# A change to a kernel

A Trainium2 kernel in raw Bass. Each change is traced through the code before it is run; then its result is given, and at the end why.

## The inputs

From the reference program:

~~~python
kernel_name = 'mk_recurrent_d1_jaxref_r8_9edaf7'
_drawn_inputs = setup_inputs
def setup_inputs(seed: int=0):
    np.random.seed(seed)
    _w = jnp.asarray
    def _L0_attn_setup():
        import jax, jax.numpy as jnp
        import numpy as np
        import math
        B, S, D = (1, 256, 512)
        H, KV, HD = (32, 8, 128)
        GROUPS = H // KV
        SYS_LEN, IMG_LEN = (35, 72)
        ENH, SUP = (1.5, 0.5)
        ROPE_BASE = 10000.0
        def _rope_cos_sin(seq_len, dtype):
            inv_freq = 1.0 / ROPE_BASE ** (jnp.arange(0, HD, 2, dtype=jnp.float32) / HD)
            pos = jnp.arange(seq_len, dtype=jnp.float32)
            freqs = pos[:, None] * inv_freq[None, :]
            emb = jnp.concatenate([freqs, freqs], axis=-1)
            return (jnp.cos(emb).astype(dtype), jnp.sin(emb).astype(dtype))
        def _rotate_half(x):
            x1, x2 = (x[..., :HD // 2], x[..., HD // 2:])
            return jnp.concatenate([-x2, x1], axis=-1)
        key = jax.random.key(seed)
        ks = jax.random.split(key, 5)
        scale = 0.02
        return {'hidden_states': jax.random.normal(ks[0], (B, S, D), dtype=jnp.float32), 'wq': jax.random.normal(ks[1], (H * HD, D), dtype=jnp.float32) * scale, 'wk': jax.random.normal(ks[2], (KV * HD, D), dtype=jnp.float32) * scale, 'wv': jax.random.normal(ks[3], (KV * HD, D), dtype=jnp.float32) * scale, 'wo': jax.random.normal(ks[4], (D, H * HD), dtype=jnp.float32) * scale}
    _L0_attn_in = _L0_attn_setup()
    def _L0_ffn_setup():
        import jax, jax.numpy as jnp
        import numpy as np
        LORA_SCALE = 16.0 / jnp.sqrt(16.0)
        TOP_K = 2
        key = jax.random.key(seed)
        k1, k2, k3, k4 = jax.random.split(key, 4)
        B_, S, D, O, E, R = (4, 256, 512, 512, 4, 16)
        x = jax.random.normal(k1, (B_, S, D), dtype=jnp.float32)
        router_w = jax.random.normal(k2, (E, D), dtype=jnp.float32) * 0.02
        A = jax.random.normal(k3, (E, R, D), dtype=jnp.float32) * 0.02
        B = jax.random.normal(k4, (O,), dtype=jnp.float32)
        B = jax.random.normal(k4, (E, O, R), dtype=jnp.float32) * 0.02
        return {'x': x, 'router_w': router_w, 'A': A, 'B': B}
    _L0_ffn_in = _L0_ffn_setup()
    _d = {'L0_attn_hidden_states': _L0_attn_in['hidden_states'], 'L0_attn_wq': _L0_attn_in['wq'], 'L0_attn_wk': _L0_attn_in['wk'], 'L0_attn_wv': _L0_attn_in['wv'], 'L0_attn_wo': _L0_attn_in['wo'], 'L0_ffn_router_w': _L0_ffn_in['router_w'], 'L0_ffn_A': _L0_ffn_in['A'], 'L0_ffn_B': _L0_ffn_in['B']}
    _x0 = _d['L0_attn_hidden_states']
    _d['L0_attn_hidden_states'] = jax.random.normal(jax.random.fold_in(jax.random.key(seed), 1), (8, 256, 512), dtype=_x0.dtype)
    del _x0
    return _d
def setup_inputs(seed=0):
    import zlib
    import numpy as np
    out = dict(_drawn_inputs(seed))
    spreads = {}
    factors = {'L0_attn_wq': 8.0,
     'L0_attn_wk': 8.0,
     'L0_attn_wv': 8.0,
     'L0_attn_wo': 8.0,
     'L0_ffn_router_w': 8.0,
     'L0_ffn_A': 8.0,
     'L0_ffn_B': 8.0}
    for name, (base, spread) in spreads.items():
        noise = np.random.default_rng([zlib.crc32(name.encode()), seed]).standard_normal(out[name].shape)
        drawn = base * np.exp(spread * noise) if base else spread * noise
        out[name] = jnp.asarray(drawn.astype(out[name].dtype))
    for name, factor in factors.items():
        out[name] = (out[name] * factor).astype(out[name].dtype)
    return out
~~~

## The kernel

This version passes the check below. Parts that the changes do not touch are left out, as marked.

~~~python
from contextlib import ExitStack
import numpy as np
import concourse.bass as bass
from concourse import mybir
F32 = mybir.dt.float32
F32R = mybir.dt.float32r
ALU = mybir.AluOpType
ACT = mybir.ActivationFunctionType
AX = mybir.AxisListType
P = 128
BATCHES, SEQ, DM = 8, 256, 512
HEADS, KV_HEADS, HD = 32, 8, 128
GROUP = HEADS // KV_HEADS
EXPERTS, RANK = 4, 16
# ... lines 15 to 18 left out
TOKENS = BATCHES * SEQ
TILES = TOKENS // P
BLOCK = 2 * SEQ
BLOCKS = TOKENS // BLOCK
BLOCK_TILES = BLOCK // P
# ... lines 24 to 28 left out
WK, WQ, WV, WO = 0, 1, 5, 6
CHUNKS = 10
AR = EXPERTS * RANK + EXPERTS
ER = EXPERTS * RANK
T_COSQ, T_SINQ, T_COSK, T_SINK, T_MASK, T_RATIO, T_IDENT = 0, 256, 512, 768, 1024, 1280, 1408
T_COLS = 1536
K, H0, H1, H2, H3 = range(5)
KINDS = ["k", "h0", "h1", "h2", "h3"]
BUF = {K: 0, H0: 1, H1: 1, H2: 0, H3: 1}
V = 5
WRITTEN = 8
FINAL = UNITS - BLOCKS
LAST = UNITS - 1
# ... lines 42 to 44 left out
def build(nc, x, w_seq, a_r, b_t, tables, out):
# ... lines 46 to 49 left out
    with ctx:
        def sb(name, shape, dt=F32, scope=ctx):
            return scope.enter_context(nc.sbuf_tensor(name, shape, dt))
        def pb(name, shape):
            return ctx.enter_context(nc.psum_tensor(name, shape, F32))
        def sem(name):
            return ctx.enter_context(nc.semaphore(name))
# ... lines 57 to 59 left out
        x_sb = sb("x_sb", [P, TILES, DM], F32, x_scope)
# ... lines 61 to 76 left out
        b_raw = sb("b_raw", [P, DM])
# ... lines 78 to 82 left out
        w_hi = sb("w_hi", [P, CHUNKS, 512], F32R)
# ... lines 84 to 88 left out
        v_hi = sb("v_hi", [P, BLOCK_TILES, HD], F32R)
        v_lo = sb("v_lo", [P, BLOCK_TILES, HD], F32R)
# ... lines 91 to 94 left out
        v_T = sb("v_T", [P, BLOCK])
        tab = sb("tab", [P, T_COLS])
        raw = sb("raw", [P, 2, 512])
        row_min = sb("row_min", [P, 2, 4])
        row_sum = sb("row_sum", [P, 4])
        row_inv = sb("row_inv", [P, 4])
        zero = sb("zero", [P, 1])
# ... lines 102 to 107 stand in the diff
        pT_hi = sb("pT_hi", [P, 2, ROWS], F32R)
        pT_lo = sb("pT_lo", [P, 2, ROWS], F32R)
        ident = tab[:, T_IDENT:T_IDENT + P]
        bank_a = pb("bank_a", [P, 512])
        bank_b = pb("bank_b", [P, 512])
        pair = [pb("pair0", [P, 2, 512]), pb("pair1", [P, 2, 512])]
        pv_ps = pb("pv_ps", [P, 512])
# ... lines 115 to 124 stand in the diff
        land_in = [sem(f"land_in{c}") for c in range(len(landing))]
        ar_in = sem("ar_in")
        b_in = sem("b_in")
        bhi_done = sem("bhi_done")
        blo_done = sem("blo_done")
        gmhi_done = sem("gmhi_done")
        stat_done = sem("stat_done")
        aggr_done = sem("aggr_done")
# ... lines 133 to 138 stand in the diff
        xlo_done = sem("xlo_done")
        arhi_done = sem("arhi_done")
        ar_done = sem("ar_done")
        gate_step = sem("gate_step")
# ... lines 143 to 150 left out
        whi_done = sem("whi_done")
        zero_done = sem("zero_done")
        w_ready = [sem(f"w_ready{c}") for c in range(CHUNKS)]
# ... lines 154 to 161 left out
        vT_done = sem("vT_done")
        vhi_done = sem("vhi_done")
        v_ready = sem("v_ready")
# ... lines 165 to 178 left out
        o_done = sem("o_done")
# ... lines 180 to 184 left out
        X_FIRST = 2 * BLOCK_TILES
# ... lines 186 to 196 left out
        for what, _ in steps[len(places):]:
# ... lines 198 to 210 left out
        def wait_side(eng, uses):
            if uses > SIDE_X:
                eng.wait_ge(side_out, uses - SIDE_X)
            elif uses:
                eng.wait_ge(xlo_done, X_FIRST + uses)
# ... lines 216 to 218 left out
        block = ctx.enter_context(nc.Block())
        def is_unit(u, n):
            return isinstance(u, int) and u == n
        def value(eng, v):
            return v if isinstance(v, int) else eng.snap(v)
        def slots(eng, u):
            return {c: value(eng, 4 * u + c) for c in range(-3, 8)}
        def units(eng, u):
            return [value(eng, u + c) if c else u for c in range(4)]
        @block.sync
# ... lines 229 to 240 stand in the diff
            def load_chunk(g, c):
                before = (c - 2) % CHUNKS
                sp.wait_ge(w_ready[before], value(sp, g + 1 if c >= 2 else g))
                sp.dma_start(raw[:, c % 2, :], w_seq[value(sp, g * CHUNKS + c), :, :]).then_inc(raw_in[c % 2], 16)
# ... lines 245 to 253 left out
            for r in range(2):
                sp.wait_ge(gate_out[r], 16 * TILES // 2)
            def load_xg(t, s):
                for dst, src in zip(xg[s], (x_t, g_dram)):
                    sp.dma_start(dst, src[t, :, :]).then_inc(xg_in[s], 16)
# ... lines 259 to 277 left out
            sp.wait_ge(out_done, 16 * TILES)
        @block.gpsimd
        def _(pool):
# ... lines 281 to 284 left out
            def inverse_std(b, t=None):
                s = slice(BLOCK_TILES * b, BLOCK_TILES * (b + 1)) if t is None else slice(t, t + 1)
                n = BLOCK_TILES if t is None else 1
                pool.wait_ge(vareps_done, BLOCK_TILES + b if t is None else t + 1)
                nc.gpsimd.tensor_tensor(rstd[:, s], meanvar[:, s, 1], minus_half[:, 0:n], ALU.pow).then_inc(rstd_done, 1)
            def split(g, c):
                r = c % 2
                pool.wait_ge(raw_in[r], value(pool, 16 * (CHUNKS // 2 * g + c // 2 - 2)))
                nc.gpsimd.tensor_tensor(w_hi[:, c, :], raw[:, r, :], zero[:, 0:1].to_broadcast([P, 512]),
                                        ALU.add).then_inc(whi_done, 1)
                pool.wait_ge(whi_done, value(pool, CHUNKS * g + c + 1))
# ... lines 296 to 307 stand in the diff
            def add_residual(t, s):
# ... lines 309 to 347 stand in the diff
                    if c2 is not None:
                        sin_product(H1, c2)
                        sin_product(H2, c2)
                    if g_next is None and i > 0:
# ... lines 352 to 355 left out
                    if i == 2 and g_next is not None:
                        pool.wait_ge(proj_done[H2], old)
                        split(g_next, WQ + 2)
                        pool.wait_ge(proj_done[H3], old)
# ... lines 360 to 362 left out
                    if i == 1 and g_next is not None:
                        pool.wait_ge(proj_done[K], old)
                        split(g_next, WK)
                        pool.wait_ge(proj_done[H0], old)
                        split(g_next, WQ)
                    if c3 is not None:
                        sin_product(K, c3)
                        sin_product(H0, c3)
                    if i == 2 and g_next is not None:
                        pool.wait_ge(proj_done[V], old)
                        split(g_next, WV)
                    if g_next is None:
# ... lines 375 to 380 stand in the diff
            add_residual(TILES - 3, 1)
        def three_pass(dst, w, x0):
            for c in range(DC):
                for n, (a, xs) in enumerate(((0, xT_hi), (0, xT_lo), (1, xT_hi))):
                    mm = nc.tensor.matmul(dst, w(a, c), xs[:, c, bass.ds(x0, BLOCK)], start=(c == 0 and n == 0),
                                          stop=(c == DC - 1 and n == 2))
            return mm
        def turn_x(t, bank):
            nc.tensor.wait_ge(norm_done, t + 1)
            for c in range(DC):
                mm = nc.tensor.transpose(bank[:, c * P:(c + 1) * P], x_sb[:, t, c * P:(c + 1) * P], ident)
            mm.then_inc(xpose_done, 1)
        def pe_side(u, j, p):
# ... lines 394 to 400 left out
            tiles = max(0, 4 * u - 1)
# ... lines 402 to 404 left out
            t0 = BLOCK_TILES * i
# ... lines 406 to 409 left out
            elif what == "ar":
# ... lines 411 to 413 left out
                three_pass(o_ps[0:AR, :], lambda w, c: (ar_hi, ar_lo)[w][:, c, :], BLOCK * i).then_inc(side_ps, 1)
            elif what == "mt":
                for t in range(BLOCK_TILES):
                    mm = nc.tensor.transpose(o_ps[:, AR * t:AR * (t + 1)], mid_T[:, t * P:(t + 1) * P],
                                             ident[0:AR, 0:AR])
                mm.then_inc(side_ps, 1)
            elif what == "gt":
# ... lines 421 to 423 left out
                for t in range(BLOCK_TILES):
                    mm = nc.tensor.transpose(o_ps[0:ER, t * P:(t + 1) * P], mid[:, t0 + t, 0:ER], ident)
                mm.then_inc(side_ps, 1)
            else:
                t = i % BLOCK_TILES
                nc.tensor.matmul(o_ps[:, :], gm_T[:, t * P:(t + 1) * P], b_hi[:, :], start=True, stop=False)
                nc.tensor.matmul(o_ps[:, :], gm_T[0:ER, t * P:(t + 1) * P], b_lo, start=False, stop=True)\
                    .then_inc(side_ps, 1)
        def project(kind, bank, chunk, x0, weights):
# ... lines 433 to 441 stand in the diff
            k0, k1 = slice(SEQ * b, SEQ * b + P), slice(SEQ * b, SEQ * b + SEQ)
            late = slice(SEQ * b + P, SEQ * b + SEQ)
            for h in range(2):
                head = 2 * hp + h
# ... lines 446 to 448 left out
                for n, (a, k) in enumerate(((q_hi, k_hi), (q_hi, k_lo), (q_lo, k_hi))):
                    mm = nc.tensor.matmul(ps[:, h, 2 * P:], a[:, head, late], k[:, k1], start=(n == 0), stop=(n == 2))
            mm.then_inc(scores_done, 1)
        def turn_probs(j):
            ps = pair[j % 2]
            for h in range(2):
                for s in range(ROWS // P):
                    mm = nc.tensor.transpose(ps[:, h, s * P:(s + 1) * P], probs[:, j % 2, h, s * P:(s + 1) * P], ident)
            mm.then_inc(pT_ps, 1)
        def prob_value(j):
# ... lines 459 to 462 left out
            for i, (dst, v, kb, p, c) in enumerate(parts):
                mm = nc.tensor.matmul(dst, v[:, 2 * b + kb, :], p[:, :, c:c + (P if kb else SEQ)], start=(i == 0), stop=(i == 5))
            mm.then_inc(pv_done, 1)
        def output_heads(b, t, bank, heads):
            rows = slice(SEQ * b + P * t, SEQ * b + P * (t + 1))
            for h in heads:
                for i, (a, w) in enumerate(((attn_hi, w_hi), (attn_hi, w_lo), (attn_lo, w_hi))):
                    mm = nc.tensor.matmul(bank, a[:, h, rows], w[:, WO + h, :], start=(h == 0 and i == 0),
                                          stop=(h == GROUP - 1 and i == 2))
            return mm
        def bank_free(kind, count):
            nc.tensor.wait_ge(cos_done[kind], count)
# ... lines 475 to 479 left out
        def output_tile(b, t, attn, before, weights=None, uses=0):
# ... lines 481 to 489 left out
        def pe_unit(u):
            pe = nc.tensor
            first, last, ahead = is_unit(u, 0), is_unit(u, LAST), not (is_unit(u, LAST) or is_unit(u, LAST - 1))
# ... lines 493 to 564 left out
            if not last:
                if ahead:
                    bank_free(K, c3)
                else:
                    pe.wait_ge(vT_done, c2)
                turn_v()
            if not last:
                bank_free(*((H0, c3) if ahead else (H3, c2)))
# ... lines 573 to 615 stand in the diff
            pe_unit(LAST - 1)
            pe_unit(LAST)
            n = 4 * UNITS
            for t in range(2):
                output_heads(1, t, pair[0][:, t, :], range(0, 2))
            pe.wait_ge(attn_ready, n)
            for t in range(2):
                output_heads(1, t, pair[0][:, t, :], range(2, GROUP)).then_inc(o_done, 1)
        def x_high(t, bank):
            nc.scalar.wait_ge(xpose_done, t + 1)
            nc.scalar.activation(xT_hi[:, :, t * P:(t + 1) * P], bank.rearrange("p (c t) -> p c t", c=DC),
                                 ACT.Copy).then_inc(xhi_done, 1)
# ... lines 628 to 630 left out
        def act_side(u, j, p):
# ... lines 632 to 660 left out
        def swap_halves(kind, bank, count, before, before_count):
            act = nc.scalar
            act.wait_ge(proj_done[kind], count)
            if before is not None:
                act.wait_ge(sum_done[before], before_count)
            r = rot[:, BUF[kind], :]
            half = HD // 2
            nc.scalar.activation(r[0:half, :], bank[half:HD, :], ACT.Copy)
            nc.scalar.activation(r[half:HD, :], bank[0:half, :], ACT.Copy).then_inc(rot_done[kind], 1)
        def q_high(kind, count, used):
            act = nc.scalar
            act.wait_ge(sum_done[kind], count)
            if used is not None:
                act.wait_ge(scores_done, used)
            nc.scalar.activation(q_hi[:, kind - H0, :], cosx[:, BUF[kind], :], ACT.Copy).then_inc(qhi_done[kind], 1)
        def k_high(count, used):
            act = nc.scalar
            act.wait_ge(sum_done[K], count)
# ... lines 679 to 696 stand in the diff
            nc.scalar.activation(probs[:, j % 2, :, 0:P], pair[j % 2][:, :, P:2 * P], ACT.Copy).then_inc(hilo_done, 1)
        def exponents(j, done):
            act = nc.scalar
            act.wait_ge(masked_done, done)
            for h in range(2):
                for qt in range(2):
                    s = probs[:, j % 2, h, P * qt:P * qt + P * (qt + 1)]
                    i = 2 * h + qt
                    a = nc.scalar.activation(s, s, ACT.Exp, bias=row_min[:, j % 2, i:i + 1], scale=-1.0,
                                             accum_out=row_sum[:, i:i + 1])
            a.then_inc(exp_done, 1)
        def normalise_rows(j, done):
            act = nc.scalar
            act.wait_ge(inv_done, done)
            for h in range(2):
                for qt in range(2):
                    s = probs[:, j % 2, h, P * qt:P * qt + P * (qt + 1)]
                    i = 2 * h + qt
                    a = nc.scalar.activation(s, s, ACT.Copy, scale=row_inv[:, i:i + 1])
            a.then_inc(probs_ready, 1)
        def rows_high(j, done, before):
            act = nc.scalar
            act.wait_ge(pT_ps, done)
            if before is not None:
                act.wait_ge(pv_done, before)
            nc.scalar.activation(pT_hi[:, :, :], pair[j % 2][:, :, 0:ROWS], ACT.Copy).then_inc(pThi_done, 1)
        def attn_high(j, done, old):
            act = nc.scalar
            act.wait_ge(pv_done, done)
            if old is not None:
                act.wait_ge(o_done, old)
            nc.scalar.activation(attn_hi[:, 2 * (j % 2):2 * (j % 2) + 2, SEQ * (j // 2):SEQ * (j // 2 + 1)],
                                 pv_ps[:, :].rearrange("p (h q) -> p h q", h=2), ACT.Copy).then_inc(attnhi_done, 1)
        def act_unit(u):
            first, last, ahead = is_unit(u, 0), is_unit(u, LAST), not (is_unit(u, LAST) or is_unit(u, LAST - 1))
# ... lines 732 to 779 left out
            if not last:
                exponents(0, n4[5])
                low_scores(1, n4[6])
                normalise_rows(0, n4[5])
            attn_high(3, n4[4], None if first else n4[0])
# ... lines 785 to 825 stand in the diff
            low_scores(1, 2)
# ... lines 827 to 833 stand in the diff
            act_unit(LAST)
        def statistics(tiles, count):
            dve = nc.vector
            for t in tiles:
                ins = nc.vector.bn_stats(stats[:, t % BLOCK_TILES, :], x_sb[:, t, :])
            ins.then_inc(stat_done, 1)
            dve.wait_ge(stat_done, count)
            for t in tiles:
                ins = nc.vector.bn_aggr(meanvar[:, t, :], stats[:, t % BLOCK_TILES, :])
            ins.then_inc(aggr_done, 1)
# ... lines 844 to 859 stand in the diff
            nc.vector.tensor_tensor(xT_lo[:, :, s], bank.rearrange("p (c t) -> p c t", c=DC),
                                    xT_hi[:, :, s].bitcast(F32), ALU.subtract).then_inc(xlo_done, 1)
        def split_ar():
            dve = nc.vector
# ... lines 864 to 872 left out
        def dve_side(u, j, p):
# ... lines 874 to 902 left out
        def route_choose():
# ... lines 904 to 925 left out
            tt(gate[:, :, :], logits, wide(gmax[:, :]), ALU.subtract).then_inc(gate_shift, 1)
        def route_weigh():
# ... lines 928 to 934 left out
            for e in range(EXPERTS):
                m = mid[:, :, RANK * e:RANK * (e + 1)]
                ins = tt(m, m, gate[:, :, e].unsqueeze(2).to_broadcast([P, TILES, RANK]), ALU.mult)
            ins.then_inc(gm_done, 1)
        def cos_product(kind, bank, count, old=None, old_count=None):
# ... lines 940 to 945 stand in the diff
                                    tab[:, s:s + SEQ].unsqueeze(1).to_broadcast([P, 2, SEQ]),
                                    ALU.mult).then_inc(cos_done[kind], 1)
        def rotate(kind, count):
            nc.vector.wait_ge(sin_done[kind], count)
            nc.vector.wait_ge(cos_done[kind], count)
            dst = k_full[:, :] if kind == K else cosx[:, BUF[kind], :]
            nc.vector.tensor_tensor(dst, cosx[:, BUF[kind], :], rot[:, BUF[kind], :], ALU.add)\
                .then_inc(sum_done[kind], 1)
        def q_low(kind, count):
            nc.vector.wait_ge(qhi_done[kind], count)
            h = kind - H0
            nc.vector.tensor_tensor(q_lo[:, h, :], cosx[:, BUF[kind], :], q_hi[:, h, :].bitcast(F32), ALU.subtract)\
                .then_inc(q_ready[kind], 1)
# ... lines 959 to 967 stand in the diff
            s = (slice(None), slice(2 * (j % 2), 2 * (j % 2) + 2), slice(SEQ * (j // 2), SEQ * (j // 2 + 1)))
            nc.vector.tensor_tensor(attn_lo[s], pv_ps[:, :].rearrange("p (h q) -> p h q", h=2),
                                    attn_hi[s].bitcast(F32), ALU.subtract).then_inc(attn_ready, 1)
        def rows_low(j, done):
            nc.vector.wait_ge(pThi_done, done)
            nc.vector.tensor_tensor(pT_lo[:, :, :], pair[j % 2][:, :, 0:ROWS], pT_hi[:, :, :].bitcast(F32),
                                    ALU.subtract).then_inc(pT_ready, 1)
        def mask_rows(j, done):
# ... lines 976 to 995 left out
        def row_inverse(done):
            nc.vector.wait_ge(exp_done, done)
            nc.vector.reciprocal(row_inv[:, :], row_sum[:, :]).then_inc(inv_done, 1)
        def add_tile(tile, done, start=False, final=None, bank=None, xg_set=None, tail=False):
# ... lines 1000 to 1009 left out
            dve.wait_ge(xg_in[xg_set], value(dve, 32 * (final // 2 + 1)) if xg_set < 2 else 32)
            nc.vector.tensor_tensor(y, y, xg[xg_set][1], ALU.mult).then_inc(y_gated, 1)
# ... lines 1012 to 1015 left out
        def dve_unit(u):
            first, last, ahead = is_unit(u, 0), is_unit(u, LAST), not (is_unit(u, LAST) or is_unit(u, LAST - 1))
# ... lines 1018 to 1020 left out
            def tile_in(b, t):
                k = 2 * b + t
                back = 4 if b else 0
                final = 4 * (u - FINAL) + k - back if closing and not (u == FINAL and b) else None
                add_tile(value(nc.vector, (4 * u + k - back + TILES) % TILES), value(nc.vector, 4 * u + k + 1 - back),
                         start=isinstance(u, int) and u - b < BLOCKS, final=final, bank=(o_ps, bank_b)[t][:, :], xg_set=t)
# ... lines 1027 to 1041 stand in the diff
            row_inverse(n4[3])
            if not last:
# ... lines 1044 to 1051 stand in the diff
                cos_product(H2, bank_b, c2)
            dve_side(u, 1, 2)
            if not last:
                q_low(H1, c2)
# ... lines 1056 to 1089 left out
            attn_low(3, n4[4])
            tile_in(0, 1)
            if ahead:
                rotate(H0, c3)
# ... lines 1094 to 1142 stand in the diff
                dve_unit(u)
            n = 4 * UNITS
            for i in range(2):
                t = TILES - 2 + i
                add_tile(t, n - 1 + i, final=t, bank=pair[0][:, i, :], xg_set=2 * i, tail=True)
def kernel(**inputs):
# ... lines 1149 to 1154 left out
    w_seq = np.ascontiguousarray(np.concatenate(
# ... lines 1156 to 1160 left out
    b_t = np.ascontiguousarray(np.asarray(inputs["L0_ffn_B"]).transpose(0, 2, 1).reshape(EXPERTS * RANK, DM))
# ... lines 1162 to 1171 left out
    tables = np.concatenate([cos, sin, cos * fold, sin * fold, mask, ratio, np.eye(P)], axis=1).astype(f32)
# ... lines 1173 to 1180 left out
~~~

## The check

Each version is built for the chip and then run in the instruction-level simulator with its race detector on. The run must end, and the outputs must be finite and agree with the reference within bounds. A version can fail by a data race, a semaphore race, a deadlock, NaN or inf, wrong values, a read of memory that it has not written, or a refusal by the build. The simulator fills memory that was never written with NaN and refuses most reads of bytes that still belong to an earlier tile. The race detector takes semaphore waits and drains, with what follows from them, as order. Queue order serves between TensorE's matmuls and transposes, except in the row-tile case below; on another engine it does not order a compute instruction's write after an earlier compute instruction's read, whatever the distance. It also counts as data races, when nothing orders them, two engines on one PSUM bank and 32-partition quadrant, reads included; two matmuls from different row tiles of one tiling mode into one bank and quadrant; and two Pool instructions in which different Q7 cores both read or both write the same 16 partitions, the cores being counted from each operand's start partition. A wait on an engine's compute instruction covers its earlier compute instructions. Most reads of SBUF or PSUM bytes last written under another tensor's name are refused, padding included.

## Change 1, to the kernel above

~~~diff
--- before.py
+++ after.py
@@ -102,6 +102,7 @@
         stats = sb("stats", [P, BLOCK_TILES, 6])
         meanvar = sb("meanvar", [P, TILES, 2])
         rstd = sb("rstd", [P, TILES])
+        shift = sb("shift", [P, TILES])
         minus_half = sb("minus_half", [P, BLOCK_TILES])
         attn_hi = sb("attn_hi", [P, GROUP, BLOCK], F32R)
         attn_lo = sb("attn_lo", [P, GROUP, BLOCK], F32R)
@@ -115,10 +116,13 @@
         o_ps = pb("o_ps", [P, 512])
         probs_flat = probs[:, :, :, :].rearrange("p i h k -> p (i h k)")
         landing = [raw[:, 0, :], raw[:, 1, :], v_T[:, :]] + [probs_flat[:, 512 * i:512 * (i + 1)] for i in range(3)]
-        first_banks = [pair[0][:, 0, :], pair[0][:, 1, :], pair[1][:, 0, :], pair[1][:, 1, :],
-                       pair[1][:, 0, :], pair[1][:, 1, :], pv_ps[:, :], o_ps[:, :]]
+        first_banks = [pair[0][:, 0, :], pair[0][:, 1, :], pair[1][:, 0, :], pair[1][:, 1, :]] + \
+                      [pair[0][:, 0, :], pair[0][:, 1, :]] * 2
+        FIRST_V, FIRST_H3 = pair[1][:, 0, :], pair[1][:, 1, :]
+        FIRST = (WK, WQ, WQ + 1, WQ + 2, WV, WQ + 3)
         mid_flat = mid[:, :, :].rearrange("p t r -> p (t r)")
         xg = [(mid_flat[:, 0:DM], mid_flat[:, DM:2 * DM]), (raw[:, 0, :], raw[:, 1, :]), (rot[:, 0, :], cosx[:, 0, :])]
+        ident_in = sem("ident_in")
         tables_in = sem("tables_in")
         x_in = [sem(f"x_in{b}") for b in range(BLOCKS)]
         x0_in = [sem(f"x0_in{t}") for t in range(BLOCK_TILES)]
@@ -133,6 +137,7 @@
         vareps_done = sem("vareps_done")
         half_done = sem("half_done")
         rstd_done = sem("rstd_done")
+        shift_done = sem("shift_done")
         norm_done = sem("norm_done")
         xpose_done = sem("xpose_done")
         xhi_done = sem("xhi_done")
@@ -229,12 +234,17 @@
         def _(sp):
             for t in range(BLOCK_TILES):
                 sp.dma_start(x_sb[:, t, :], x_t[t, :, :]).then_inc(x0_in[t], 16)
-            for c in range(len(landing)):
+            for c in range(WQ + 1):
+                sp.dma_start(landing[c], w_seq[c, :, :]).then_inc(land_in[c], 16)
+            sp.dma_start(tab[:, 0:T_IDENT], tables[:, 0:T_IDENT]).then_inc(tables_in, 16)
+            for c in range(WQ + 1, len(landing)):
                 sp.dma_start(landing[c], w_seq[c, :, :]).then_inc(land_in[c], 16)
             for b in range(1, BLOCKS):
                 sp.dma_start(x_sb[:, BLOCK_TILES * b:BLOCK_TILES * (b + 1), :],
                              x_t[BLOCK_TILES * b:BLOCK_TILES * (b + 1), :, :].rearrange("t p d -> p t d"))\
                   .then_inc(x_in[b], 16)
+            for half in range(2):
+                sp.dma_start(b_raw[ER * half:ER * (half + 1), :], b_t).then_inc(b_in, 16)
             for c in range(WO, WO + 2):
                 sp.wait_ge(w_ready[c - WO], 1)
                 sp.dma_start(raw[:, c % 2, :], w_seq[c, :, :]).then_inc(raw_in[c % 2], 16)
@@ -296,12 +306,14 @@
                 nc.gpsimd.tensor_tensor(w_lo[:, c, :], raw[:, r, :], w_hi[:, c, :].bitcast(F32),
                                         ALU.subtract).then_inc(w_ready[c], 1)
             def first_low(c):
-                pool.wait_ge(whi_done, c + 1)
+                pool.wait_ge(whi_done, FIRST.index(c) + 1)
                 nc.gpsimd.tensor_tensor(w_lo[:, c, :], landing[c], w_hi[:, c, :].bitcast(F32), ALU.subtract)\
                     .then_inc(w_ready[c], 1)
             def sin_product(kind, count):
                 s = T_SINK if kind == K else T_SINQ
                 v = rot[:, BUF[kind], :].rearrange("p (b t) -> p b t", b=2)
+                if is_unit(count, 1):
+                    pool.wait_ge(tables_in, 16)
                 pool.wait_ge(rot_done[kind], count)
                 nc.gpsimd.tensor_tensor(v, v, tab[:, s:s + SEQ].unsqueeze(1).to_broadcast([P, 2, SEQ]),
                                         ALU.mult).then_inc(sin_done[kind], 1)
@@ -309,39 +321,19 @@
                 y = y_sum[:, t, :]
                 pool.wait_ge(y_gated, t + 1)
                 nc.gpsimd.tensor_tensor(y, y, xg[s][0], ALU.add).then_inc(y_final, 1)
-            for t in range(BLOCK_TILES):
-                inverse_std(0, t)
-            for c in range(WQ + 2):
-                first_low(c)
-            inverse_std(1)
-            first_low(WQ + 2)
-            pool.wait_ge(tables_in, 16)
-            sin_product(K, 1)
-            first_low(WV)
-            sin_product(H0, 1)
-            first_low(WQ + 3)
-            sin_product(H1, 1)
-            sin_product(H2, 1)
-            sin_product(H3, 1)
-            sin_product(H0, 2)
-            inverse_std(2)
-            sin_product(K, 2)
             def group(g, g_next):
-                first = is_unit(g, 0)
+                first = 1 if is_unit(g, 0) else 0
                 u0 = value(pool, 4 * g)
                 old = None if g_next is None else value(pool, u0 + 4)
-                for i in range(BLOCKS):
+                for i in range(first, BLOCKS):
                     c2 = None if g_next is None and i == 3 else value(pool, u0 + i + 2)
                     c3 = None if g_next is None and i >= 2 else value(pool, u0 + i + 3)
                     if g_next is None and i > 0:
                         add_residual(4 * i - 2, 0)
                     if i == 0:
-                        if not first:
-                            pool.wait_ge(o_done, value(pool, 4 * u0))
+                        pool.wait_ge(o_done, value(pool, 4 * u0))
                         split(g, WO)
                         split(g, WO + 1)
-                        if first:
-                            inverse_std(3)
                     if i == 2 and g_next is not None:
                         pool.wait_ge(proj_done[H1], old)
                         split(g_next, WQ + 1)
@@ -375,6 +367,37 @@
                         add_residual(4 * i, 0)
                         if i < 3:
                             add_residual(4 * i + 1, 1)
+            def pool_opening():
+                inverse_std(0, 0)
+                inverse_std(0, 1)
+                inverse_std(0, 2)
+                first_low(WK)
+                inverse_std(0, 3)
+                first_low(WQ)
+                first_low(WQ + 1)
+                inverse_std(1)
+                sin_product(K, 1)
+                first_low(WQ + 2)
+                sin_product(H0, 1)
+                first_low(WV)
+                inverse_std(2)
+                first_low(WQ + 3)
+                sin_product(H1, 1)
+                sin_product(H2, 1)
+                sin_product(H3, 1)
+                inverse_std(3)
+                sin_product(H0, 2)
+                sin_product(K, 2)
+                split(0, WO)
+                split(0, WO + 1)
+                sin_product(H1, 2)
+                sin_product(H2, 2)
+                split(0, WO + 2)
+                split(0, WO + 3)
+                sin_product(H3, 2)
+                sin_product(K, 3)
+                sin_product(H0, 3)
+            pool_opening()
             group(0, 1)
             loop(pool, 1, KV_HEADS - 1, lambda g: group(g, pool.snap(g + 1)))
             group(KV_HEADS - 1, None)
@@ -433,9 +456,9 @@
             nc.tensor.wait_ge(w_ready[chunk], weights)
             three_pass(bank[:, :], lambda w, c: (w_hi, w_lo)[w][:, chunk, c * P:(c + 1) * P], x0)\
                 .then_inc(proj_done[kind], 1)
-        def turn_v():
+        def turn_v(bank=bank_a):
             for t in range(BLOCK_TILES):
-                mm = nc.tensor.transpose(bank_a[:, t * P:(t + 1) * P], v_T[:, t * P:(t + 1) * P], ident)
+                mm = nc.tensor.transpose(bank[:, t * P:(t + 1) * P], v_T[:, t * P:(t + 1) * P], ident)
             mm.then_inc(vt_ps, 1)
         def scores(j):
             b, hp, ps = j // 2, j % 2, pair[j % 2]
@@ -573,43 +596,43 @@
             output_tile(0, 1, n4[2], n4[0] if last else None)
         @block.tensor
         def _(pe):
-            pe.wait_ge(tables_in, 16)
-            def keep_clock(columns, times):
+            pe.wait_ge(ident_in, 16)
+            def keep_clock(times):
                 for _ in range(times):
-                    nc.tensor.matmul(o_ps[:, 0:columns], ident, tab[:, 0:columns], start=True, stop=True)
-            keep_clock(512, 2)
+                    nc.tensor.matmul(o_ps[:, 0:P], ident, ident, start=True, stop=True)
+            keep_clock(8)
             for t in range(BLOCK_TILES):
                 turn_x(t, first_banks[t])
-                keep_clock(P, 2)
-            keep_clock(512, 1)
+                keep_clock(2)
+            keep_clock(4)
             pe.wait_ge(xlo_done, BLOCK_TILES)
             project(K, bank_a, WK, 0, 1)
             project(H0, bank_b, WQ, 0, 1)
             project(H1, pv_ps, WQ + 1, 0, 1)
             project(H2, o_ps, WQ + 2, 0, 1)
-            bank_free(K, 1)
-            project(V, bank_a, WV, 0, 1)
             turn_x(4, first_banks[4])
             turn_x(5, first_banks[5])
-            bank_free(H0, 1)
-            project(H3, bank_b, WQ + 3, 0, 1)
+            project(V, FIRST_V, WV, 0, 1)
+            pe.wait_ge(xlo_done, 5)
+            turn_x(6, first_banks[6])
+            pe.wait_ge(xlo_done, 6)
+            turn_x(7, first_banks[7])
+            project(H3, FIRST_H3, WQ + 3, 0, 1)
+            pe.wait_ge(vT_done, 1)
+            bank_free(H1, 1)
+            turn_v(pv_ps)
+            pe.wait_ge(xlo_done, X_FIRST)
             for kind in (K, H0, H1):
                 pe.wait_ge(q_ready[kind], 1)
             scores(0)
-            bank_free(H1, 1)
-            turn_x(6, first_banks[6])
-            bank_free(H2, 1)
-            turn_x(7, first_banks[7])
-            pe.wait_ge(vT_done, 1)
-            turn_v()
-            pe.wait_ge(xlo_done, X_FIRST)
+            bank_free(H0, 1)
+            project(H0, bank_b, WQ, BLOCK, 1)
+            bank_free(K, 1)
+            project(K, bank_a, WK, BLOCK, 1)
             bank_free(H3, 1)
-            project(H0, bank_b, WQ, BLOCK, 1)
             for kind in (H2, H3):
                 pe.wait_ge(q_ready[kind], 1)
             scores(1)
-            pe.wait_ge(v_ready, 1)
-            project(K, bank_a, WK, BLOCK, 1)
             for u in range(WRITTEN):
                 pe_unit(u)
             loop(pe, WRITTEN, LAST - 1, pe_unit)
@@ -679,18 +702,18 @@
             if used is not None:
                 act.wait_ge(scores_done, used)
             nc.scalar.activation(k_hi, k_full[:, :], ACT.Copy).then_inc(qhi_done[K], 1)
-        def copy_vT(count, before_count):
+        def copy_vT(count, before_count, bank=bank_a):
             act = nc.scalar
             act.wait_ge(proj_done[V], count)
             if before_count is not None:
                 act.wait_ge(vt_ps, before_count)
-            nc.scalar.activation(v_T[:, :], bank_a[:, :], ACT.Copy).then_inc(vT_done, 1)
-        def v_high(count, used):
+            nc.scalar.activation(v_T[:, :], bank[:, :], ACT.Copy).then_inc(vT_done, 1)
+        def v_high(count, used, bank=bank_a):
             act = nc.scalar
             act.wait_ge(vt_ps, count)
             if used is not None:
                 act.wait_ge(pv_done, used)
-            nc.scalar.activation(v_hi[:, :, :], bank_a[:, :].rearrange("p (k d) -> p k d", k=BLOCK_TILES),
+            nc.scalar.activation(v_hi[:, :, :], bank[:, :].rearrange("p (k d) -> p k d", k=BLOCK_TILES),
                                  ACT.Copy).then_inc(vhi_done, 1)
         def low_scores(j, done):
             nc.scalar.wait_ge(scores_done, done)
@@ -785,41 +808,51 @@
             if not last:
                 v_high(c2, n4[4])
                 exponents(1, n4[6])
-        @block.scalar
-        def _(act):
-            nc.scalar.dma_start(tab[:, :], tables).then_inc(tables_in, 16)
-            for half in range(2):
-                nc.scalar.dma_start(b_raw[ER * half:ER * (half + 1), :], b_t).then_inc(b_in, 16)
-            def first_high(c):
-                nc.scalar.wait_ge(land_in[c], 16)
-                nc.scalar.activation(w_hi[:, c, :], landing[c], ACT.Copy).then_inc(whi_done, 1)
-            for t in range(BLOCK_TILES - 1):
-                x_high(t, first_banks[t])
+        def x_shifted(t0, t1, count):
+            nc.scalar.wait_ge(shift_done, count)
+            for t in range(t0, t1):
+                nc.scalar.activation(x_sb[:, t, :], x_sb[:, t, :], ACT.Identity, bias=shift[:, t:t + 1],
+                                     scale=rstd[:, t:t + 1]).then_inc(norm_done, 1)
+        def first_high(c):
+            nc.scalar.wait_ge(land_in[c], 16)
+            nc.scalar.activation(w_hi[:, c, :], landing[c], ACT.Copy).then_inc(whi_done, 1)
+        def weights_split():
+            for c in (WQ + 2, WQ + 3, WV):
+                nc.scalar.wait_ge(w_ready[c], 1)
+        def act_opening():
+            x_shifted(0, 1, 1)
+            x_shifted(1, 2, 2)
+            x_high(0, first_banks[0])
             first_high(WK)
-            x_high(BLOCK_TILES - 1, first_banks[BLOCK_TILES - 1])
-            for c in range(WQ, WQ + 3):
-                first_high(c)
+            x_shifted(2, 3, 3)
+            x_high(1, first_banks[1])
+            x_shifted(3, 4, 4)
+            x_high(2, first_banks[2])
+            first_high(WQ)
+            x_high(3, first_banks[3])
+            first_high(WQ + 1)
+            first_high(WQ + 2)
             swap_halves(K, bank_a, 1, None, None)
             first_high(WV)
+            x_shifted(4, 8, 5)
             swap_halves(H0, bank_b, 1, None, None)
             first_high(WQ + 3)
             k_high(1, None)
             swap_halves(H1, pv_ps, 1, H0, 1)
             q_high(H0, 1, None)
+            x_shifted(8, 12, 6)
+            x_high(4, first_banks[4])
+            x_high(5, first_banks[5])
+            copy_vT(1, None, FIRST_V)
             swap_halves(H2, o_ps, 1, K, 1)
             q_high(H1, 1, None)
-            copy_vT(1, None)
-            x_high(4, first_banks[4])
-            x_high(5, first_banks[5])
-            swap_halves(H3, bank_b, 1, H1, 1)
-            act.wait_ge(w_ready[WQ + 2], 1)
-            act.wait_ge(w_ready[WQ + 3], 1)
-            act.wait_ge(w_ready[WV], 1)
+            x_high(6, first_banks[6])
+            x_high(7, first_banks[7])
+            swap_halves(H3, FIRST_H3, 1, H1, 1)
+            weights_split()
             low_scores(0, 1)
             q_high(H2, 1, None)
-            x_high(6, first_banks[6])
-            x_high(7, first_banks[7])
-            v_high(1, None)
+            v_high(1, None, pv_ps)
             q_high(H3, 1, None)
             exponents(0, 1)
             swap_halves(H0, bank_b, 2, H3, 1)
@@ -827,7 +860,50 @@
             normalise_rows(0, 1)
             swap_halves(K, bank_a, 2, H2, 1)
             exponents(1, 2)
-            for u in range(WRITTEN):
+            x_shifted(12, 16, 7)
+            rows_high(0, 1, None)
+            normalise_rows(1, 2)
+            low_scores(2, 3)
+            q_high(H0, 2, 3)
+            rows_high(1, 2, 1)
+            attn_high(0, 1, None)
+            exponents(2, 3)
+            act_side(0, 1, 0)
+            swap_halves(H1, bank_a, 2, H0, 2)
+            low_scores(3, 4)
+            act_side(0, 1, 1)
+            k_high(2, 4)
+            normalise_rows(2, 3)
+            attn_high(1, 2, None)
+            swap_halves(H2, bank_b, 2, K, 2)
+            act_side(0, 1, 2)
+            q_high(H1, 2, 3)
+            act_side(0, 1, 3)
+            rows_high(2, 3, 2)
+            exponents(3, 4)
+            act_side(0, 2, 0)
+            swap_halves(H3, bank_b, 2, H1, 2)
+            copy_vT(2, 1)
+            low_scores(0, 5)
+            act_side(0, 2, 1)
+            normalise_rows(3, 4)
+            q_high(H2, 2, 4)
+            attn_high(2, 3, None)
+            swap_halves(K, bank_a, 3, H2, 2)
+            q_high(H3, 2, 4)
+            swap_halves(H0, bank_b, 3, H3, 2)
+            rows_high(3, 4, 3)
+            exponents(0, 5)
+            low_scores(1, 6)
+            normalise_rows(0, 5)
+            attn_high(3, 4, None)
+            v_high(2, 4)
+            exponents(1, 6)
+        @block.scalar
+        def _(act):
+            nc.scalar.dma_start(ident, tables[:, T_IDENT:T_COLS]).then_inc(ident_in, 16)
+            act_opening()
+            for u in range(1, WRITTEN):
                 act_unit(u)
             loop(act, WRITTEN, LAST - 1, act_unit)
             act_unit(LAST - 1)
@@ -844,16 +920,16 @@
             dve.wait_ge(aggr_done, count)
             s = slice(tiles[0], tiles[-1] + 1)
             nc.vector.tensor_scalar(meanvar[:, s, 1], meanvar[:, s, 1], EPS, None, ALU.add).then_inc(vareps_done, 1)
-        def normalise(tiles, count):
+        def shifts(t0, t1, count):
             nc.vector.wait_ge(rstd_done, count)
-            for t in tiles:
-                nc.vector.tensor_scalar(x_sb[:, t, :], x_sb[:, t, :], meanvar[:, t, 0:1], rstd[:, t:t + 1],
-                                        ALU.subtract, ALU.mult).then_inc(norm_done, 1)
+            nc.vector.scalar_tensor_tensor(out=shift[:, t0:t1], in0=meanvar[:, t0:t1, 0], scalar=-1.0,
+                                           in1=rstd[:, t0:t1], op0=ALU.mult, op1=ALU.mult).then_inc(shift_done, 1)
+        def first_statistics(t):
+            nc.vector.wait_ge(x0_in[t], 16)
+            statistics([t], t + 1)
         def block_statistics(b):
             nc.vector.wait_ge(x_in[b], 16)
             statistics(range(BLOCK_TILES * b, BLOCK_TILES * (b + 1)), BLOCK_TILES + b)
-        def block_normalise(b):
-            normalise(range(BLOCK_TILES * b, BLOCK_TILES * (b + 1)), BLOCK_TILES + b)
         def x_low(t, bank):
             s = slice(t * P, (t + 1) * P)
             nc.vector.wait_ge(xhi_done, t + 1)
@@ -940,6 +1016,8 @@
             s = T_COSK if kind == K else T_COSQ
             if old is not None:
                 nc.vector.wait_ge(q_ready[old], old_count)
+            if is_unit(count, 1):
+                nc.vector.wait_ge(tables_in, 16)
             nc.vector.wait_ge(rot_done[kind], count)
             nc.vector.tensor_tensor(cosx[:, BUF[kind], :].rearrange("p (b t) -> p b t", b=2),
                                     bank[:, :].rearrange("p (b t) -> p b t", b=2),
@@ -959,9 +1037,9 @@
         def k_low(count):
             nc.vector.wait_ge(qhi_done[K], count)
             nc.vector.tensor_tensor(k_lo, k_full[:, :], k_hi.bitcast(F32), ALU.subtract).then_inc(q_ready[K], 1)
-        def v_low(count):
+        def v_low(count, bank=bank_a):
             nc.vector.wait_ge(vhi_done, count)
-            nc.vector.tensor_tensor(v_lo[:, :, :], bank_a[:, :].rearrange("p (k d) -> p k d", k=BLOCK_TILES),
+            nc.vector.tensor_tensor(v_lo[:, :, :], bank[:, :].rearrange("p (k d) -> p k d", k=BLOCK_TILES),
                                     v_hi[:, :, :].bitcast(F32), ALU.subtract).then_inc(v_ready, 1)
         def attn_low(j, done):
             nc.vector.wait_ge(attnhi_done, done)
@@ -1027,15 +1105,11 @@
             rows_low(0, n4[1])
             if not first:
                 tile_in(1, 0)
-            if first:
-                block_statistics(3)
             mask_rows(2, n4[3])
             if not last:
                 q_low(H0, c2)
             if not first:
                 tile_in(1, 1)
-            if first:
-                block_normalise(2)
             rows_low(1, n4[2])
             attn_low(0, n4[1])
             dve_side(u, 1, 0)
@@ -1044,8 +1118,6 @@
                 cos_product(H1, bank_a, c2, H0, c2)
             mask_rows(3, n4[4])
             dve_side(u, 1, 1)
-            if first:
-                block_normalise(3)
             if not last:
                 rotate(H1, c2)
                 k_low(c2)
@@ -1094,49 +1166,97 @@
             if not last:
                 v_low(c2)
                 row_inverse(n4[6])
-        @block.vector
-        def _(dve):
-            for t in range(BLOCK_TILES):
-                dve.wait_ge(x0_in[t], 16)
-                statistics([t], t + 1)
-                if t > 0:
-                    normalise([t - 1], t)
-            normalise([BLOCK_TILES - 1], BLOCK_TILES)
-            for t in range(BLOCK_TILES):
-                x_low(t, first_banks[t])
+        def dve_opening():
+            first_statistics(0)
+            first_statistics(1)
+            shifts(0, 1, 1)
+            first_statistics(2)
+            shifts(1, 2, 2)
+            x_low(0, first_banks[0])
+            first_statistics(3)
+            shifts(2, 3, 3)
+            x_low(1, first_banks[1])
+            shifts(3, 4, 4)
+            x_low(2, first_banks[2])
+            x_low(3, first_banks[3])
             block_statistics(1)
-            dve.wait_ge(tables_in, 16)
+            shifts(4, 8, 5)
             cos_product(K, bank_a, 1)
-            block_normalise(1)
-            cos_product(H0, bank_b, 1)
             rotate(K, 1)
             k_low(1)
+            cos_product(H0, bank_b, 1)
             rotate(H0, 1)
+            block_statistics(2)
             q_low(H0, 1)
             cos_product(H1, pv_ps, 1, H0, 1)
+            shifts(8, 12, 6)
+            x_low(4, first_banks[4])
+            x_low(5, first_banks[5])
             cos_product(H2, o_ps, 1)
             rotate(H1, 1)
             q_low(H1, 1)
             rotate(H2, 1)
-            x_low(4, first_banks[4])
-            x_low(5, first_banks[5])
-            cos_product(H3, bank_b, 1, H1, 1)
+            x_low(6, first_banks[6])
+            x_low(7, first_banks[7])
+            cos_product(H3, FIRST_H3, 1, H1, 1)
             mask_rows(0, 1)
             q_low(H2, 1)
-            x_low(6, first_banks[6])
-            x_low(7, first_banks[7])
             rotate(H3, 1)
-            v_low(1)
+            v_low(1, pv_ps)
             q_low(H3, 1)
             row_inverse(1)
             cos_product(H0, bank_b, 2, H3, 1)
             mask_rows(1, 2)
             rotate(H0, 2)
-            block_statistics(2)
             cos_product(K, bank_a, 2, H2, 1)
             rotate(K, 2)
             row_inverse(2)
-            for u in range(WRITTEN):
+            block_statistics(3)
+            shifts(12, 16, 7)
+            rows_low(0, 1)
+            mask_rows(2, 3)
+            q_low(H0, 2)
+            rows_low(1, 2)
+            attn_low(0, 1)
+            dve_side(0, 1, 0)
+            row_inverse(3)
+            cos_product(H1, bank_a, 2, H0, 2)
+            mask_rows(3, 4)
+            dve_side(0, 1, 1)
+            rotate(H1, 2)
+            k_low(2)
+            cos_product(H2, bank_b, 2)
+            dve_side(0, 1, 2)
+            q_low(H1, 2)
+            dve_side(0, 1, 3)
+            rows_low(2, 3)
+            attn_low(1, 2)
+            rotate(H2, 2)
+            row_inverse(4)
+            dve_side(0, 2, 0)
+            cos_product(H3, bank_b, 2, H1, 2)
+            mask_rows(0, 5)
+            dve_side(0, 2, 1)
+            rotate(H3, 2)
+            q_low(H2, 2)
+            q_low(H3, 2)
+            cos_product(K, bank_a, 3, H2, 2)
+            rows_low(3, 4)
+            attn_low(2, 3)
+            add_tile(0, 1, start=True, bank=o_ps[:, :])
+            cos_product(H0, bank_b, 3, H3, 2)
+            row_inverse(5)
+            mask_rows(1, 6)
+            rotate(K, 3)
+            attn_low(3, 4)
+            add_tile(1, 2, start=True, bank=bank_b[:, :])
+            rotate(H0, 3)
+            v_low(2)
+            row_inverse(6)
+        @block.vector
+        def _(dve):
+            dve_opening()
+            for u in range(1, WRITTEN):
                 dve_unit(u)
             loop(dve, WRITTEN, FINAL, dve_unit)
             for u in range(FINAL, UNITS):
~~~

### Trace

1. The hunks in order.
 - New SBUF `shift` [P, 16].
 - `first_banks` reworked so that tiles 4 to 7 use the two banks of pair[0]. `FIRST_V` and `FIRST_H3` are the banks of pair[1], and `FIRST` gives a chunk order. New semaphores `ident_in` and `shift_done`.
 - SP queue: tables loaded as columns 0:1408 after three weight chunks; `b_raw` loads moved here.
 - Pool: `first_low` counts by `FIRST.index`, `sin_product` gains a `tables_in` wait, and `pool_opening` replaces the old prologue and trip i=0 of group 0.
 - PE: `turn_v` takes a bank, `keep_clock` uses only `ident`, and the prologue is reordered.
 - ACT: `copy_vT` and `v_high` take a bank, `x_shifted` normalises with an Identity activation, and `act_opening` also stands in for unit 0.
 - DVE: `normalise` is replaced by `shifts`, unit 0 is written out in `dve_opening`, and the `if first` lines leave `dve_unit`.

2. `shift` and its operands. `shifts` computes (mean * -1) * rstd into `shift[:, t0:t1]`, with in0 `meanvar[:, t0:t1, 0]` and in1 `rstd[:, t0:t1]`, both [P, n] in SBUF from partition 0. Both inputs start in the same quadrant, so the Vector hazard that the Trainium skill describes for inputs in different quadrants does not arise. ACT then forms rstd * x + shift, which equals (x - mean) * rstd. The skill states the activation as func(scale * in + bias), with per-partition operands allowed. DVE writes `shift` before `shift_done`, and ACT waits that count first. `rstd` reaches ACT through DVE's wait on `rstd_done`. This closes.

3. Weight counting. `FIRST` is (0, 1, 2, 3, 5, 4). ACT issues `first_high` for WK, WQ, WQ+1, WQ+2, WV, WQ+3, that is 0, 1, 2, 3, 5, 4. Does `first_low(WV)` wait for the right count? Its index is 4, so it waits for 5, and WV is ACT's fifth split. WQ+3 waits for 6. `split(0, WO)` then waits for 7, the seventh increment. Consistent.

4. Tables and identity. PE waits `ident_in` at 16 before using `ident`, whose 128 columns come from ACT's own DMA. The remaining 1408 columns come under `tables_in`. DVE's first use is `cos_product(K, bank_a, 1)`, where `is_unit(count, 1)` holds and the wait is taken. Pool's `sin_product(K, 1)` waits too. The two DMA destinations are disjoint, so each semaphore describes its own bytes.

5. First banks on PE. `turn_x(4)` and `turn_x(5)` reuse pair[0] after `xlo_done` reached 4. Tile 6 waits for 5 and tile 7 for 6, so each bank's earlier reader has finished. `project(V, FIRST_V, ...)` and `project(H3, FIRST_H3, ...)` write pair[1], whose tiles 2 and 3 were read before count 4. `turn_v(pv_ps)` follows `bank_free(H1, 1)` and `vT_done`. `scores(0)` follows `xlo_done` at 8. `scores(1)` follows `bank_free(H3, 1)` and the earlier `vT_done`. These bank reuses are ordered.

6. Landing buffers. `copy_vT` overwrites `v_T`, where WQ+1 landed. PE's V projection waits `w_ready[WV]`; Pool's WV split comes after its WQ+1 split, and a wait on an instruction covers earlier ones. The `probs` landings are protected by `weights_split` before `low_scores(0, 1)`. Ordered.

7. Statistics handshake, tiles 0 to 3. `statistics([t], t + 1)` raises `vareps_done` to 1..4. Pool's `inverse_std(0, t)` waits for t + 1 and raises `rstd_done` to 1..4, and `shifts` waits for 1..4. On DVE, `first_statistics(1)` precedes `shifts(0, 1, 1)`, and so on, so every Pool wait is fed before DVE waits for the answer.

8. Blocks 1 and 2. `block_statistics(1)` raises `vareps_done` to 5 before DVE's first `cos_product`. Pool's `inverse_std(1)` waits for 5, and `sin_product(K, 1)` follows. No cycle. `block_statistics(2)` raises it to 6 after `rotate(H0, 1)`, which needs `sin_done[H0]` at 1. Pool issues `sin_product(H0, 1)` before `inverse_std(2)`, whose wait is 6. Again no cycle.

9. Block 3. Pool's order is:
 `sin_product(H3, 1)`, `inverse_std(3)`, `sin_product(H0, 2)`, `sin_product(K, 2)`.
 `inverse_std(3)` has t = None, so `pool.wait_ge(vareps_done, BLOCK_TILES + b ...)` waits for 4 + 3 = 7. Where does the seventh increment come from? The printed incrementer is the `tensor_scalar` in `statistics`, once per call. The seventh call is `block_statistics(3)`, since four first calls and blocks 1 and 2 make six.
 DVE's order before that call is:
 `cos_product(H0, bank_b, 2, H3, 1)`, `mask_rows(1, 2)`, `rotate(H0, 2)`, `cos_product(K, bank_a, 2, H2, 1)`, `rotate(K, 2)`, `row_inverse(2)`, `block_statistics(3)`.

10. Can `rotate(H0, 2)` pass without the blocked Pool instruction? It starts with `nc.vector.wait_ge(sin_done[kind], count)`, so it needs `sin_done[H0]` at 2. The increments come from `sin_product(H0, ...)`, one per call. Pool has issued only `sin_product(H0, 1)` before `inverse_std(3)`; the second call stands directly behind that wait. Thus Pool holds at `vareps_done` 6 of 7, and DVE holds at `sin_done[H0]` 1 of 2. Each engine's wait blocks its own later instructions, so no timing can break the circle. The old text had DVE's `block_statistics(3)` in unit 0 and Pool's `inverse_std(3)` after `split(g, WO + 1)`, behind both `sin_product(H0, 2)` and `sin_product(K, 2)`, so there Pool served DVE's rotates first.

11. Remaining places. `add_tile(0, 1, start=True, bank=o_ps[:, :])` and the call for tile 1 match what `tile_in(0, t)` gives for u = 0. `act_side` and `dve_side` appear with the same six index pairs. Parts of the old unit 0 order are left out, so its full equality cannot be checked, but execution cannot get there.

12. Weighing. The counts, banks and operands checked before block 3 hold. The Pool/DVE cycle on `vareps_done` and `sin_done[H0]` is met on every schedule, in the opening, ahead of the unit 0 work of Pool and DVE. The forecast is a deadlock.

Verdict before the run: it deadlocks (chance of passing: 3 in 100).

### Result

The version deadlocked.

~~~text
DeadlockException: Deadlock detected!
simulate(): machine quiescent with 62 timeline(s) still parked — deadlock:
  core 0 I-288: parked on SemWait { wait: SyncWait { sync_type: semaphore, id: 123, ant_name: Some("vareps_done"), wait_mode: sem_ge_imm, wait_value: Some(7), wait_reg: None }, receive_overhead_ns: 35 }
  core 0 I-3925: parked on SemWait { wait: SyncWait { sync_type: semaphore, id: 126, ant_name: Some("shift_done"), wait_mode: sem_ge_imm, wait_value: Some(7), wait_reg: None }, receive_overhead_ns: 8 }
[cut]
~~~

## Trying a fix

Steps 9 and 10 found this fault. The message's `vareps_done` wait for 7 is Pool's `inverse_std(3)`; its `shift_done` wait for 7 is ACT's `x_shifted(12, 16, 7)`, starved downstream. DVE's line is cut. Pool must serve both count-2 sine products first, so its wait moves behind them.

~~~diff
--- before.py
+++ after.py
@@ -386,7 +386,7 @@
                 sin_product(H2, 1)
                 sin_product(H3, 1)
-                inverse_std(3)
                 sin_product(H0, 2)
                 sin_product(K, 2)
+                inverse_std(3)
                 split(0, WO)
                 split(0, WO + 1)
~~~

Pool now raises `sin_done[H0]` and `sin_done[K]` to 2 before waiting for `vareps_done` 7. DVE can finish `rotate(K, 2)`, and `row_inverse(2)` needs only ACT's `exponents(1, 2)`, which precedes ACT's shift wait. All increment totals stay. `prob_value` can lean on `pT_ready` for the dropped `v_ready` wait, because `rows_low(0, 1)` follows `v_low(1, pv_ps)`. The remaining risk is a fault in the rewritten unit 0 that the deadlock hid, with several helpers left out. Chance of passing: 85 in 100.

The patched version passed the check.

The run confirms that the check ends without deadlock, race or wrong values; the patched version was not run on a chip. The patch cures the fault with no added wait, and the change stays whole. It gives up only the early place of block 3's inverse deviation on Pool. By the code, moving `block_statistics(3)` ahead of `rotate(H0, 2)` on DVE would also break the circle (not run), so Pool must serve both products first only while DVE's order stays as it is. The forecast's use of `pT_ready` in `prob_value` is a guess at left-out lines.

## Why change 1 failed

The deciding rule comes from the code: each queue's later instruction waits behind its earlier one, so two waits never pass when the feeder of each stands behind the other wait. Before the change, Pool issued both count-2 products ahead of its block 3 wait. A chip would hang too (not run): the Trainium skill, on debugging hangs, names an unsatisfiable set of semaphore waits as a cause.

The trace in hindsight. The forecast of a deadlock was right, and steps 9 and 10 decided it; both hold on a recount. One detail of step 1 is false: `range(WQ + 1)` with `WQ` = 1 covers two chunks, so the tables load follows two weight chunks, not three. The verdict does not rest on it.

Step 11 rests partly on left-out lines, since `closing` and most of `add_tile` are not printed. The patched version keeps these lines and passed, so the check found no fault there.

To carry over. When a change reorders an engine's queue, take each wait that moved, or whose feeder moved, and find the instruction that feeds it. Then check that neither the feeder nor anything ahead of it on its own engine needs, directly or through other engines, something that stands behind that wait.
